# A change to a kernel

A Trainium2 kernel in Tile for eight cores. Each change is traced through the code before it is run; then its result is given, and at the end why.

## The inputs

From the reference program:

~~~python
kernel_name = 'mk_seq_postln_d1_jaxref_r8_7c0e26'
_drawn_inputs = setup_float32
def setup_float32(seed: int=0):
    np.random.seed(seed)
    _w = jnp.asarray
    def _L0_attn_setup():
        import jax, jax.numpy as jnp
        import numpy as np
        B, T, D = (1, 256, 512)
        H, G = (32, 8)
        HD = D // H
        REP = H // G
        KV_DIM = 2 * HD * G
        key = jax.random.key(0)
        k0, k1, k2, k3 = jax.random.split(key, 4)
        x = jax.random.normal(k0, (B, T, D), dtype=jnp.float32)
        Wq = jax.random.normal(k1, (D, D), dtype=jnp.float32) * 0.02
        Wkv = jax.random.normal(k2, (D, KV_DIM), dtype=jnp.float32) * 0.02
        Wo = jax.random.normal(k3, (D, D), dtype=jnp.float32) * 0.02
        bo = jnp.zeros((D,), dtype=jnp.float32)
        return {'x': x, 'Wq': Wq, 'Wkv': Wkv, 'Wo': Wo, 'bo': bo}
    _L0_attn_in = _L0_attn_setup()
    def _L0_ffn_setup():
        import jax, jax.numpy as jnp
        import numpy as np
        B_, S, D_IN, D_OUT = (4, 256, 512, 512)
        N, RANK, ALPHA = (8, 16, 32)
        SCALE = ALPHA / RANK
        key = jax.random.key(0)
        kx, ka, kb, kw, kbias = jax.random.split(key, 5)
        x = jax.random.normal(kx, (B_, S, D_IN), dtype=jnp.float32)
        lora_A = jax.random.normal(ka, (N, RANK, D_IN), dtype=jnp.float32) * (1.0 / np.sqrt(D_IN))
        lora_B = jax.random.normal(kb, (N, D_OUT, RANK), dtype=jnp.float32) * (1.0 / np.sqrt(RANK))
        W = jax.random.normal(kw, (D_OUT, D_IN), dtype=jnp.float32) * (1.0 / np.sqrt(D_IN))
        bias = jax.random.normal(kbias, (D_OUT,), dtype=jnp.float32) * 0.01
        lora_weights = jnp.full((N,), 1.0 / N, dtype=jnp.float32)
        return {'x': x, 'lora_A': lora_A, 'lora_B': lora_B, 'W': W, 'bias': bias, 'lora_weights': lora_weights}
    _L0_ffn_in = _L0_ffn_setup()
    _d = {'L0_attn_x': _L0_attn_in['x'], 'L0_attn_Wq': _L0_attn_in['Wq'], 'L0_attn_Wkv': _L0_attn_in['Wkv'], 'L0_attn_Wo': _L0_attn_in['Wo'], 'L0_attn_bo': _L0_attn_in['bo'], 'L0_ffn_lora_A': _L0_ffn_in['lora_A'], 'L0_ffn_lora_B': _L0_ffn_in['lora_B'], 'L0_ffn_W': _L0_ffn_in['W'], 'L0_ffn_bias': _L0_ffn_in['bias'], 'L0_ffn_lora_weights': _L0_ffn_in['lora_weights']}
    _x0 = _d['L0_attn_x']
    _d['L0_attn_x'] = jax.random.normal(jax.random.fold_in(jax.random.key(0), 1), (1, 1024, 512), dtype=_x0.dtype)
    del _x0
    return _d
def setup_float32(seed=0):
    import zlib
    import numpy as np
    out = dict(_drawn_inputs(seed))
    spreads = {'L0_attn_bo': (0.0, 0.1), 'L0_ffn_lora_weights': (0.125, 0.2)}
    factors = {'L0_attn_Wq': 8.0, 'L0_attn_Wkv': 3.362, 'L0_attn_Wo': 3.759, 'L0_ffn_bias': 8.0}
    for name, (base, spread) in spreads.items():
        noise = np.random.default_rng([zlib.crc32(name.encode()), seed]).standard_normal(out[name].shape)
        drawn = base * np.exp(spread * noise) if base else spread * noise
        out[name] = jnp.asarray(drawn.astype(out[name].dtype))
    for name, factor in factors.items():
        out[name] = (out[name] * factor).astype(out[name].dtype)
    return out
def setup_inputs():
    return {k: jnp.asarray(v).astype(jnp.bfloat16) for k, v in setup_float32(0).items()}
~~~

## The kernel

This version passes the check below.

~~~python
import contextlib
import math
import numpy as np
import ml_dtypes
import concourse.bass as bass
import concourse.tile as tile
from concourse import mybir
from concourse.libnrt import PhysicalAddress, get_dma_mask_from_physical, logical_to_physical_core_id
BF = mybir.dt.bfloat16
F32 = mybir.dt.float32
U32 = mybir.dt.uint32
ACT = mybir.ActivationFunctionType
ALU = mybir.AluOpType
ENG = mybir.EngineType
AX = mybir.AxisListType
EPS = 1e-5
def input_shard_spec():
    return {
        "L0_ffn_W": ("hbm", ("core_a", "core_b")),
        "L0_ffn_lora_A": (None, None, ("core_a", "core_b")),
        "L0_ffn_lora_B": (None, "hbm", None),
    }
def kernel(tc, ins, outs):
    nc = tc.nc
    x = ins["L0_attn_x"]
    wq, wkv, wo, bo = ins["L0_attn_Wq"], ins["L0_attn_Wkv"], ins["L0_attn_Wo"], ins["L0_attn_bo"]
    la, lb, w, bias, lw = (ins["L0_ffn_lora_A"], ins["L0_ffn_lora_B"], ins["L0_ffn_W"],
                           ins["L0_ffn_bias"], ins["L0_ffn_lora_weights"])
    out = outs[0]
    k_, i_ = np.arange(128)[:, None], np.arange(16)[None, :]
    tab_np = np.zeros((8, 128, 22), np.float32)
    for c in range(8):
        tab_np[c, :, :16] = k_ <= 8 * i_ + c
        tab_np[c, :, 16] = (np.arange(128) // 16) % 2 == 0
        tab_np[c, :, 17] = (np.arange(128) // 16) % 2 == 1
        tab_np[c, :, 18 + c % 2] = 1
        if c // 4 == c % 2:
            tab_np[c, :, 20 + c // 2 % 2] = 1
    tab_d = nc.inline_tensor(tab_np.astype(ml_dtypes.bfloat16), name="tab")
    cap_np = np.where(np.arange(512) <= 8 * np.arange(64)[None, :, None] + np.arange(8)[:, None, None], 3e38, -3e38)
    cap_d = nc.inline_tensor(cap_np.astype(ml_dtypes.bfloat16), name="cap")
    gm_d = nc.inline_tensor((np.arange(128)[:, None] // 16 == np.arange(8)).astype(np.float32), name="gm")
    with (
        tc.sbuf_pool(name="const", bufs=1) as cp,
        tc.sbuf_pool(name="xr", bufs=3) as xp,
        tc.sbuf_pool(name="pp", bufs=6) as pp,
        tc.sbuf_pool(name="wk", bufs=2) as wk,
        tc.psum_pool(name="pS", bufs=1) as pS,
        tc.psum_pool(name="pacc", bufs=1) as pacc,
        tc.psum_pool(name="pj", bufs=2) as pj,
        contextlib.ExitStack() as stack,
        tc.manual_schedule(engines={ENG.PE, ENG.Activation, ENG.DVE, ENG.Pool, ENG.SP}),
    ):
        xs = cp.tile([128, 512], BF, name="xs")
        tab = cp.tile([128, 22], BF, name="tab")
        wq_s = cp.tile([128, 4, 512], BF, name="wq_s")
        wkv_s = cp.tile([128, 4, 256], BF, name="wkv_s")
        xa = cp.tile([128, 4, 512], BF, name="xa")
        xo = cp.tile([128, 512], BF, name="xo")
        wo_s = cp.tile([128, 4, 512], BF, name="wo_s")
        w_s = cp.tile([128, 2, 128], BF, name="w_s")
        la_s = cp.tile([128, 128], BF, name="la_s")
        lb_s = cp.tile([128, 2, 8, 16], BF, name="lb_s")
        lw_s = cp.tile([128, 8], BF, name="lw_s")
        bo_s = cp.tile([1, 512], BF, name="bo_s")
        bias_s = cp.tile([1, 512], BF, name="bias_s")
        xr = x[0].rearrange("(kb p) d -> p kb d", p=128)
        xi = x[0].rearrange("(i c) d -> i c d", c=8)
        wq_r = wq.rearrange("(kt p) n -> p kt n", p=128)
        nc.scalar.dma_start(out=wq_s[:, 0:2], in_=wq_r[:, 0:2])
        nc.scalar.dma_start(out=xa[:, 0, :], in_=xr[:, 0, :])
        nc.scalar.preload_act_table_set("natural_log_exp_and_others")
        pid = nc.sync.partition_id()
        nc.sync.dma_start(out=xs[:].unsqueeze(1), in_=xi[:, bass.ds(pid, 1), :])
        nc.sync.dma_start(out=wq_s[:, 2:4], in_=wq_r[:, 2:4])
        nc.sync.dma_start(out=wkv_s[:], in_=wkv.rearrange("(kt p) n -> p kt n", p=128))
        nc.sync.dma_start(out=tab[:].unsqueeze(1), in_=tab_d.rearrange("c k i -> k c i")[:, bass.ds(pid, 1), :])
        nc.sync.dma_start(out=xa[:, 1, :], in_=xr[:, 1, :])
        nc.sync.dma_start(out=xa[:, 2:4, :], in_=xr[:, 2:4, :])
        nc.sync.dma_start(out=xo[:].unsqueeze(1), in_=xr[:, bass.ds(4 + pid // 2, 1), :])
        for ob in range(2):
            nc.sync.dma_start(out=lb_s[:, ob], in_=lb.rearrange("n (ob o) r -> o ob n r", o=128)[:, ob])
        nc.sync.dma_start(out=lw_s[:], in_=lw[:].unsqueeze(0).to_broadcast([128, 8]))
        nc.sync.dma_start(out=la_s[:], in_=la.rearrange("n r d -> (n r) d"))
        nc.sync.dma_start(out=w_s[:], in_=w.rearrange("(ob p) n -> p ob n", p=128))
        wo_v = wo.rearrange("(g r d) n -> r g d n", g=8, r=4)
        for r in range(4):
            nc.sync.dma_start(out=wo_s[:, r, :], in_=wo_v[r])
        nc.sync.dma_start(out=bo_s[:], in_=bo[:].unsqueeze(0))
        nc.sync.dma_start(out=bias_s[:], in_=bias[:].unsqueeze(0))
        zero = cp.tile([128, 512], BF, name="zero")
        vp = cp.tile([128, 8, 8, 32], BF, name="vp")
        oz = cp.tile([128, 2, 32], BF, name="oz")
        row1 = cp.tile([1, 128], BF, name="row1")
        epst = cp.tile([128, 1], F32, name="epst")
        mhalf = cp.tile([64, 1], F32, name="mhalf")
        ocol = cp.tile([128, 2], BF, name="ocol")
        ident = cp.tile([128, 128], BF, name="ident")
        osq = cp.tile([128, 64], BF, name="osq")
        share = cp.tile([128, 384], BF, name="share")
        shares = cp.tile([128, 8, 384], BF, name="shares")
        every = [cp.tile([64, 7, 512], BF, name=f"every{h}") for h in range(2)]
        nc.vector.memset(zero[:], 0.0)
        nc.vector.memset(vp[:].rearrange("p a b c -> p (a b c)").bitcast(U32), 0)
        nc.vector.memset(oz[:], 0.0)
        for e in range(2):
            nc.vector.memset(oz[:, e, 16 * e : 16 * e + 16], 1.0)
        nc.gpsimd.memset(ident[:], 1.0)
        nc.gpsimd.affine_select(out=ident[:], in_=ident[:], compare_op=ALU.is_equal, fill=0.0, base=0,
                                pattern=[[-1, 128]], channel_multiplier=1)
        nc.vector.memset(row1[:], 1.0)
        nc.gpsimd.memset(epst[:], EPS)
        nc.gpsimd.memset(mhalf[:], -0.5)
        nc.vector.memset(ocol[:, 0:1], 1.0 / 512)
        nc.vector.memset(ocol[:, 1:2], -1.0 / 512)
        nc.vector.memset(osq[:], 1.0 / 512)
        cap = cp.tile([64, 512], BF, name="cap")
        gm = cp.tile([128, 8], F32, name="gm")
        nc.sync.dma_start(out=cap[:].unsqueeze(1), in_=cap_d.rearrange("c i k -> i c k")[:, bass.ds(pid, 1), :])
        nc.sync.dma_start(out=gm[:], in_=gm_d[:, :])
        ones = cp.tile([128, 1], BF, name="ones")
        nc.gpsimd.memset(ones[:], 1.0)
        for h in range(2):
            nc.gpsimd.memset(every[h][:].rearrange("p a b -> p (a b)").bitcast(U32), 0)
        S = [pS.tile([128, 3 - s, 512], F32, name=f"S{s}") for s in range(2)]
        acc = pacc.tile([128, 2, 4, 64], F32, name="acc")
        def warm(k):
            for _ in range(k):
                nc.tensor.matmul(acc[:].rearrange("p e r i -> p (e r i)"), lhsT=zero[:, 0:128], rhs=zero[:], start=True, stop=True)
        warm(6)
        xTs = {}
        def transpose_block(key, src, evac, bank=None):
            if bank is None:
                ps = pj.tile([128, 4, 128], BF, name="tp", tag="pj")
            else:
                ps = bank.bitcast(BF)[:, 0:512].rearrange("p (t i) -> p t i", t=4)
            for t in range(4):
                nc.tensor.transpose(ps[:, t, :], src[:, 128 * t : 128 * t + 128], ident[:])
            dst = cp.tile([128, 4, 128], BF, name="xsT") if key == "own" else xp.tile([128, 4, 128], BF, name="xT")
            evac(dst[:], ps[:])
            xTs[key] = dst
        def dve_copy(o, i):
            nc.vector.tensor_copy(o, i)
        def act_copy(o, i):
            nc.scalar.copy(o, i)
        kT = cp.tile([128, 4, 128], BF, name="kT")
        wqr = cp.tile([128, 4, 4, 128], BF, name="wqr")
        wkc = cp.tile([128, 4, 128], BF, name="wkc")
        evod = cp.tile([128, 6], F32, name="evod")
        qT = [cp.tile([128, 4, 128], BF, name=f"qT{p}") for p in range(2)]
        wk_v = wkv_s[:].rearrange("p kt (g two d) -> p kt two g d", g=8, two=2)
        def project_T(kb, bank=None):
            transpose_block(kb, xo[:] if kb == "share" else xa[:, kb, :], dve_copy, bank)
        def values(kbs):
            return vp[:, kbs].rearrange("p m (j e) (x d) -> p m j (e x) d", e=2, d=16)[:, :, :, 0::3, :]
        def project_KV(kb, bank=None):
            if bank is None:
                ps = pj.tile([128, 2, 128], F32, name="kvps", tag="pj")
            else:
                ps = bank[:, 0:256].rearrange("p (a k) -> p a k", a=2)
            for t in range(4):
                nc.tensor.matmul(ps[:, 0, :], lhsT=wkc[:, t, :], rhs=xTs[kb][:, t, :], start=(t == 0), stop=(t == 3),
                                 skip_group_check=True)
            for t in range(4):
                nc.tensor.matmul(ps[:, 1, :], lhsT=xTs[kb][:, t, :], rhs=wk_v[:, t, 1], start=False, stop=(t == 3),
                                 skip_group_check=True)
            if kb == "share":
                kpart = wk.tile([128, 128], F32, name="kpart")
                nc.vector.tensor_scalar(kpart[:], ps[:, 0, :], evod[:, 2:3], None, op0=ALU.mult)
                nc.vector.scalar_tensor_tensor(share[:, 0:128], ps[:, 1, :], evod[:, 3:4], kpart[:], op0=ALU.mult, op1=ALU.add)
                return
            nc.vector.tensor_copy(kT[:, kb, :], ps[:, 0, :])
            nc.vector.tensor_copy(values(slice(kb, kb + 1))[:, 0], ps[:, 1, :].rearrange("p (j e d) -> p j e d", j=4, e=2))
        def project_Q(h, banks=None):
            hs = slice(64 * h, 64 * h + 64)
            for k in range(2):
                bank = banks[k] if banks else pj.tile([128, 512], F32, name="qps", tag="pj")[:]
                qps = bank[:, 0:128].rearrange("p (r i) -> p r i", r=2)
                for r in range(2):
                    for t in range(4):
                        nc.tensor.matmul(qps[:, r], lhsT=wqr[:, t, 2 * k + r, :], rhs=xTs["own"][:, t, hs],
                                         start=(t == 0), stop=(t == 3))
                for e in range(2):
                    o = qT[e][:, 2 * k : 2 * k + 2, hs]
                    if h == 0 and k == 0:
                        nc.scalar.activation(o, qps, ACT.Copy, scale=evod[:, e : e + 1])
                    else:
                        nc.vector.tensor_scalar(o, qps, evod[:, e : e + 1], None, op0=ALU.mult)
        def units(h, *blocks):
            res = []
            for kbs in blocks:
                for j in range(4):
                    parts, col = [], 0
                    for kb in kbs:
                        wi = 64 - max(0, 16 * kb - 64 * h)
                        parts.append((kb, col, wi))
                        col += 8 * wi
                    res.append((h, j, parts, col))
            return res
        rest = units(0, (0,), (1,), (2, 3))
        batches = []
        for later in (units(1, (0,), (1,), (2,), (4,), (5,), (6, 7), (3,)), None):
            while rest:
                k = 1 if len(batches) == 1 else 3 - len(batches) % 2
                batches.append(rest[:k])
                rest = rest[k:]
            if later:
                NA, rest = len(batches), later
        P_of = {}
        def runs(n):
            b = batches[n]
            cuts = [k for k in range(len(b)) if k == 0 or b[k][2] != b[k - 1][2]] + [len(b)]
            return [(a, z - a, b[a][0], b[a][2], b[a][3]) for a, z in zip(cuts, cuts[1:])]
        def keys(kb):
            return kT[:, kb, :] if kb < 4 else shares[:, 2 * (kb - 4), 0:128]
        def spread_values():
            v = shares[:].rearrange("p (m two) f -> p m two f", two=2)[:, :, 1, 0:128]
            for m in range(4):
                nc.vector.tensor_copy(values(slice(4 + m, 5 + m))[:, 0], v[:, m].rearrange("p (j e d) -> p j e d", j=4, e=2))
        def matmuls(n):
            res = []
            for e in range(2):
                for k in range(2):
                    for b, (h, j, parts, width) in enumerate(batches[n]):
                        if k < len(parts):
                            kb, col, wi = parts[k]
                            res.append((b, h, j, e, k, kb, col + 4 * e * wi, wi))
            return res
        def scores(n):
            for b, h, j, e, k, kb, col, wi in matmuls(n):
                nc.tensor.matmul(S[n % 2][:, b, col : col + 4 * wi].rearrange("p (r i) -> p r i", r=4),
                                 lhsT=keys(kb)[32 * j : 32 * j + 32],
                                 rhs=qT[e][32 * j : 32 * j + 32, :, 64 * h + 64 - wi : 64 * h + 64],
                                 start=(e == 0 and k == 0), stop=True, skip_group_check=True)
        def exps(n):
            P = P_of[n] = pp.tile([128, 3, 512], BF, name="P")
            spans = []
            for b, nb, h, parts, width in runs(n):
                if spans and spans[-1][2] == width:
                    spans[-1][1] += nb
                else:
                    spans.append([b, nb, width])
            for b, nb, width in spans:
                nc.scalar.activation(P[:, b : b + nb, 0:width], S[n % 2][:, b : b + nb, 0:width], ACT.Exp, scale=0.25)
        def masks(n):
            for b, nb, h, parts, width in runs(n):
                for kb, col, wi in parts:
                    if kb // 4 == h:
                        P = P_of[n][:, b : b + nb, col : col + 8 * wi].rearrange("p b (g i) -> p b g i", g=8)[:, :, :, 0:16]
                        eng = nc.gpsimd if kb % 4 < 2 else nc.vector
                        eng.tensor_tensor(P, P, tab[:, 0:16].unsqueeze(1).unsqueeze(1).to_broadcast([128, nb, 8, 16]),
                                          op=ALU.mult)
        where = [(n, b) for n, batch in enumerate(batches) for b in range(len(batch))]
        rows = [[(n, b, batches[n][b]) for n, b in where[k : k + 4]] for k in range(0, len(where), 4)]
        def weigh(row):
            parts = rows[row][0][2][2]
            h = rows[row][0][2][0]
            for e in range(2):
                for kb, col, wi in parts:
                    for a in range(2):
                        for n, b, (_, j, _, _) in rows[row]:
                            nc.tensor.matmul(acc[32 * j : 32 * j + 32, a, :, 64 - wi : 64],
                                             lhsT=oz[:, e, :] if a else vp[:, kb, 2 * j + e, :],
                                             rhs=P_of[n][:, b, col + 4 * e * wi : col + 4 * e * wi + 4 * wi].rearrange(
                                                 "p (r i) -> p r i", r=4),
                                             start=(kb == 0 and e == 0 and a == 0), stop=(row == len(rows) - 1),
                                             skip_group_check=True)
        def spin(k):
            for _ in range(k):
                nc.tensor.matmul(S[0][:, 2, :], lhsT=zero[:, 0:128], rhs=zero[:], start=True, stop=True)
        lw2 = cp.tile([128, 8], F32, name="lw2")
        lbs = cp.tile([128, 2, 128], BF, name="lbs")
        idf = cp.tile([128, 2, 128], BF, name="idf")
        bsT = cp.tile([128, 256], BF, name="bsT")
        wsum = cp.tile([128, 4], F32, name="wsum")
        woc = cp.tile([128, 4, 512], BF, name="woc")
        bsum = cp.tile([1, 1], F32, name="bsum")
        boc = cp.tile([1, 512], BF, name="boc")
        nmr = cp.tile([1, 2, 128], BF, name="nmr")
        def scale_lora():
            nc.gpsimd.tensor_scalar(lw2[:], lw_s[:], 2.0, None, op0=ALU.mult)
            for ob in range(2):
                nc.gpsimd.tensor_scalar(idf[:, ob, :], ident[:], evod[:, 4 + ob : 5 + ob], None, op0=ALU.mult)
                nc.gpsimd.tensor_tensor(lbs[:, ob].rearrange("p (n r) -> p n r", n=8), lb_s[:, ob],
                                        lw2[:].unsqueeze(2).to_broadcast([128, 8, 16]), op=ALU.mult)
        def center_wo(r):
            nc.vector.tensor_scalar(woc[:, r, :], wo_s[:, r, :], 1.0 / 512, 0.0, op0=ALU.mult, op1=ALU.add,
                                    accum_out=wsum[:, r : r + 1])
            nc.vector.tensor_scalar(woc[:, r, :], wo_s[:, r, :], wsum[:, r : r + 1], None, op0=ALU.subtract)
        def center_bo():
            nc.vector.tensor_scalar(boc[:], bo_s[:], 1.0 / 512, 0.0, op0=ALU.mult, op1=ALU.add, accum_out=bsum[:])
            nc.vector.tensor_scalar(boc[:], bo_s[:], bsum[:], None, op0=ALU.subtract)
        def lora_T():
            bps = pj.tile([128, 2, 128], BF, name="bps", tag="pj")
            for ob in range(2):
                nc.tensor.transpose(bps[:, ob, :], lbs[:, ob, :], ident[:])
            nc.vector.tensor_copy(bsT[:], bps[:].rearrange("p a b -> p (a b)"))
        def ffn_weight():
            wps = pj.tile([128, 256], F32, name="wps", tag="pj")
            nc.tensor.matmul(wps[:], lhsT=la_s[:], rhs=bsT[:], start=True, stop=False, skip_group_check=True)
            for ob in range(2):
                o = wps[:, 128 * ob : 128 * ob + 128]
                nc.tensor.matmul(o, lhsT=w_s[:, ob, :], rhs=ident[:], start=False, stop=False, skip_group_check=True)
                nc.tensor.matmul(o, lhsT=ident[:], rhs=idf[:, ob, :], start=False, stop=True, skip_group_check=True)
            nc.vector.tensor_copy(share[:, 128:384], wps[:])
        def exchange():
            sem = cc.sems[2]
            inc = cc.remote_dma_broadcast_einops(shares[:], share[:], remote_sem=sem, repeat="R p f -> S p R f")
            cc.wait_inc(sem, inc, acquire=[shares[:]])
        def own_mean():
            mps = pj.tile([1, 128], F32, name="mps", tag="pj")
            for t in range(4):
                nc.tensor.matmul(mps[:], lhsT=ocol[:, 1:2], rhs=xTs["own"][:, t, :], start=(t == 0), stop=(t == 3))
            nc.vector.tensor_copy(nmr[:, 0, :], mps[:])
            nc.vector.tensor_tensor(nmr[:, 1, :], mps[:], nmr[:, 0, :], op=ALU.subtract)
        T = [dict(mine=cp.tile([64, 512], BF, name=f"mine{h}")) for h in range(2)]
        def spare(rows=128):
            return pj.tile([rows, 512], F32, name="tail", tag="pj")[:]
        def collect(h):
            accv = acc[:].rearrange("p a r i -> p a (r i)")
            if h == 0:
                T[0]["sums"] = wk.tile([128, 2, 256], F32, name="sums")
                nc.vector.tensor_copy(T[0]["sums"][:], accv)
                T[0]["sums"] = T[0]["sums"][:]
            else:
                T[1]["sums"] = accv
        def normalise(h):
            sums = T[h]["sums"]
            lnl = wk.tile([128, 256], F32, name="lnl")
            rec = T[h]["rec"] = wk.tile([128, 256], F32, name="rec")
            ctxT = T[h]["ctxT"] = wk.tile([128, 4, 64], BF, name="ctxT")
            nc.scalar.activation(lnl[:], sums[:, 1], ACT.Ln)
            nc.scalar.activation(rec[:], lnl[:], ACT.Exp, scale=-1.0)
            nc.vector.tensor_tensor(ctxT[:].rearrange("p r i -> p (r i)"), sums[:, 0], rec[:], op=ALU.mult)
        def y_at(h, t):
            yp = T[h]["yp"]
            return yp[0][:, 64 * t : 64 * t + 64] if len(yp) == 1 else yp[t // 2][:, 64 * (t % 2) : 64 * (t % 2) + 64]
        def y_start(h, banks=None):
            hs = slice(64 * h, 64 * h + 64)
            T[h]["yp"] = banks or [spare()]
            for t in range(4):
                nc.tensor.matmul(y_at(h, t), lhsT=ident[:], rhs=xTs["own"][:, t, hs], start=(t == 0 or t == 2 and len(T[h]["yp"]) == 2),
                                 stop=False, skip_group_check=True)
            for t in range(4):
                nc.tensor.matmul(y_at(h, t), lhsT=boc[:, 128 * t : 128 * t + 128], rhs=row1[:, 0:64], start=False, stop=False,
                                 skip_group_check=True)
                for a in range(2):
                    nc.tensor.matmul(y_at(h, t), lhsT=row1[:], rhs=nmr[:, a, hs], start=False, stop=False, skip_group_check=True)
        def y_finish(h):
            ctxT, yp = T[h]["ctxT"], T[h]["yp"]
            yT = T[h]["yT"] = wk.tile([128, 256], BF, name="yT")
            sq = T[h]["sq"] = wk.tile([128, 256], BF, name="sq")
            for t in range(4):
                for r in range(4):
                    nc.tensor.matmul(y_at(h, t), lhsT=woc[:, r, 128 * t : 128 * t + 128], rhs=ctxT[:, r, :],
                                     start=False, stop=(r == 3), skip_group_check=True)
            if len(yp) == 1:
                nc.vector.tensor_copy(yT[:], yp[0][:, 0:256])
                nc.vector.tensor_tensor(sq[:], yT[:], yT[:], op=ALU.mult)
            else:
                nc.vector.tensor_copy(yT[:, 0:128], yp[0][:, 0:128])
                nc.vector.tensor_tensor(sq[:, 0:128], yT[:, 0:128], yT[:, 0:128], op=ALU.mult)
                nc.scalar.copy(yT[:, 128:256], yp[1][:, 0:128])
                nc.scalar.activation(sq[:, 128:256], yp[1][:, 0:128], ACT.Square)
        def variance(h, ts=range(4), bank=None):
            sq = T[h]["sq"]
            if ts[0] == 0:
                T[h]["vps"] = spare(64) if bank is None else bank[0:64]
            ps = T[h]["vps"]
            for t in ts:
                nc.tensor.matmul(ps[:, 0:64], lhsT=osq[:], rhs=sq[:, 64 * t : 64 * t + 64], start=(t == 0),
                                 stop=(t == 3), skip_group_check=True)
                nc.tensor.matmul(ps[:, 64:65], lhsT=sq[:, 64 * t : 64 * t + 64], rhs=ocol[:, 0:1], start=False,
                                 stop=(t == 3), skip_group_check=True)
        def variance_rest(h):
            ps = T[h]["vps"]
            lnr = wk.tile([1, 64], F32, name="lnr")
            stdr = T[h]["stdr"] = wk.tile([1, 64], BF, name="stdr")
            eps2 = T[h]["eps2"] = wk.tile([64, 1], F32, name="eps2")
            nc.scalar.activation(lnr[:], ps[0:1, 0:64], ACT.Ln, bias=epst[0:1])
            nc.scalar.activation(stdr[:], lnr[:], ACT.Exp, scale=0.5)
            nc.vector.tensor_scalar(eps2[:], ps[0:64, 64:65], EPS, EPS, op0=ALU.add, op1=ALU.mult)
        def z_on(h, *banks):
            T[h]["z"] = [(512 * k // len(banks), 512 // len(banks), bank[0:64, 0 : 512 // len(banks)]) for k, bank in enumerate(banks)]
        def ffn_main(h, parts=(0,), ts=range(4)):
            yT = T[h]["yT"]
            for lo, n, z in [T[h]["z"][p] for p in parts]:
                for t in ts:
                    nc.tensor.matmul(z, lhsT=yT[:, 64 * t : 64 * t + 64],
                                     rhs=shares[:, 2 * t + lo // 256 : 2 * t + (lo + n) // 256, 128:384], start=(t == 0),
                                     stop=False, skip_group_check=True)
        def ffn_bias(h, parts=(0,)):
            for lo, n, z in [T[h]["z"][p] for p in parts]:
                nc.tensor.matmul(z, lhsT=T[h]["stdr"][:], rhs=bias_s[:, lo : lo + n], start=False, stop=True,
                                 skip_group_check=True)
        def final_stats(h):
            z = T[h]["z"]
            st2 = wk.tile([64, len(z), 6], F32, name=f"st2{len(z)}")
            mv2 = T[h]["mv2"] = wk.tile([64, 2], F32, name="mv2")
            for k, (_, _, zk) in enumerate(z):
                nc.vector.bn_stats(st2[:, k], zk)
            nc.vector.bn_aggr(mv2[:], st2[:])
        def final(h):
            mv2, mine = T[h]["mv2"], T[h]["mine"]
            z = T[h]["z"]
            rs2 = wk.tile([64, 1], F32, name="rs2")
            v2 = wk.tile([64, 1], F32, name="v2")
            if h == 0:
                nc.vector.tensor_scalar(v2[:], mv2[:, 1:2], T[h]["eps2"][:], None, op0=ALU.add)
                nc.gpsimd.tensor_tensor(rs2[:], v2[:], mhalf[:], op=ALU.pow)
            else:
                nc.scalar.activation(v2[:], mv2[:, 1:2], ACT.Ln, bias=T[h]["eps2"][:])
                nc.scalar.activation(rs2[:], v2[:], ACT.Exp, scale=-0.5)
            if len(z) == 2:
                zc = wk.tile([64, 256], F32, name="zc")
                nc.vector.tensor_scalar(zc[:], z[1][2], mv2[:, 0:1], None, op0=ALU.subtract)
                nc.scalar.activation(mine[:, 256:512], zc[:], ACT.Copy, scale=rs2[:])
            lo, n, zk = z[0]
            nc.vector.tensor_scalar(mine[:, 0:n], zk, mv2[:, 0:1], rs2[:], op0=ALU.subtract, op1=ALU.mult)
        def check_sums(h):
            rec = T[h]["rec"]
            junk = wk.tile([128, 256], BF, name="junk")
            cnt = wk.tile([128, 2], F32, name="cnt")
            fit = T[h]["fit"] = wk.tile([128, 2], BF, name="fit")
            nc.vector.tensor_scalar(junk[:], rec[:], math.exp(-60), 0.0, op0=ALU.is_ge, op1=ALU.add, accum_out=cnt[:, 0:1])
            nc.vector.tensor_scalar(junk[:], rec[:], math.exp(60), 0.0, op0=ALU.is_le, op1=ALU.add, accum_out=cnt[:, 1:2])
            nc.vector.tensor_copy(fit[:], cnt[:])
        def count_sums(h):
            ps = T[h]["fits"] = spare(1)[:, 0:2]
            nc.tensor.matmul(ps, lhsT=ones[:], rhs=T[h]["fit"][:], start=True, stop=True)
        def flag_sums(h):
            junk = wk.tile([1, 2], F32, name="junk2")
            cnt = wk.tile([1, 1], F32, name="cntf")
            flag = T[h]["flag"] = wk.tile([1, 1], mybir.dt.int32, name="flag")
            nc.vector.tensor_scalar(junk[:], T[h]["fits"], 1.0, 0.0, op0=ALU.mult, op1=ALU.add, accum_out=cnt[:])
            nc.vector.tensor_scalar(flag[:], cnt[:], 65535.5, None, op0=ALU.is_lt)
        def with_max(h):
            engines = (ENG.PE, ENG.Activation, ENG.DVE, ENG.Pool, ENG.SP)
            unfit = nc.values_load(T[h]["flag"][0:1, 0:1], engines=engines, min_val=0, max_val=1,
                                   skip_runtime_bounds_check_because="the result of a comparison, 0 or 1")
            hs = slice(64 * h, 64 * h + 64)
            nh = 1 + h
            with tc.If(unfit != 0, preferred_fallthrough_block=False, name=f"max{h}"):
                qs = wk.tile([128, 4, 64], BF, name="fq")
                qz = wk.tile([128, 64], BF, name="fz")
                ss = wk.tile([64, 2, 512], F32, name="fs")
                mx = wk.tile([64, 1], F32, name="fm")
                pb = wk.tile([64, 2, 4, 128], BF, name="fp")
                pT = wk.tile([128, 2, 4, 64], BF, name="fpT")
                rl = wk.tile([64, 1], F32, name="fr")
                v2 = wk.tile([64, 32], F32, name="fv")
                cq = wk.tile([64, 4, 128], BF, name="fc")
                sp, tp, bank = S[0][0:64, 0, :], S[1][:, 0, :], S[0][:, 1, :]
                tb = tp.bitcast(BF)[:, 0:512].rearrange("p (a b i) -> p a b i", a=2, b=4)
                nc.vector.tensor_tensor(qs[:], qT[0][:, :, hs], qT[1][:, :, hs], op=ALU.add)
                with tc.For_i(0, 32, name=f"head{h}") as hd:
                    g, r = hd // 4, hd % 4
                    nc.vector.tensor_scalar(qz[:].unsqueeze(1), qs[:, bass.ds(r, 1), :], gm[:, bass.ds(g, 1)], None, op0=ALU.mult)
                    for a in range(nh):
                        rhs = kT[:] if a == 0 else shares[:].rearrange("p (m two) f -> p m two f", two=2)[:, :, 0, 0:128]
                        nc.tensor.matmul(sp, lhsT=qz[:], rhs=rhs, start=True, stop=True)
                        if a == h:
                            nc.vector.tensor_tensor(ss[:, a], sp, cap[:], op=ALU.min)
                        else:
                            nc.vector.tensor_copy(ss[:, a], sp)
                    nc.vector.tensor_reduce(mx[:], ss[:, 0:nh].rearrange("p a k -> p (a k)"), axis=AX.X, op=ALU.max)
                    nc.vector.tensor_scalar(mx[:], mx[:], -0.25, None, op0=ALU.mult)
                    nc.scalar.activation(pb[:, 0:nh].rearrange("p a b k -> p (a b k)"),
                                         ss[:, 0:nh].rearrange("p a k -> p (a k)"), ACT.Exp, scale=0.25, bias=mx[:])
                    for a in range(nh):
                        for b in range(4):
                            nc.tensor.transpose(tb[:, a, b, :], pb[:, a, b, :], ident[0:64, 0:64])
                    nc.vector.tensor_copy(pT[:, 0:nh], tb[:, 0:nh])
                    o = tp[0:64, 256:304]
                    for kb in range(4 * nh):
                        nc.tensor.matmul(o[:, 0:32].unsqueeze(1), lhsT=pT[:, kb // 4, kb % 4, :], rhs=vp[:, kb, bass.ds(g, 1), :],
                                         start=(kb == 0), stop=False, skip_group_check=True)
                        nc.tensor.matmul(o[:, 32:48], lhsT=pT[:, kb // 4, kb % 4, :], rhs=oz[:, 0, 0:16],
                                         start=False, stop=(kb == 4 * nh - 1), skip_group_check=True)
                    nc.vector.reciprocal(rl[:], o[:, 32:33])
                    nc.vector.tensor_scalar(v2[:], o[:, 0:32], rl[:], None, op0=ALU.mult)
                    nc.vector.tensor_tensor(cq[:, bass.ds(r, 1), bass.ds(16 * g, 16)], v2[:, 0:16].unsqueeze(1),
                                            v2[:, 16:32].unsqueeze(1), op=ALU.add)
                ctxT = T[h]["ctxT"] = wk.tile([128, 4, 64], BF, name="ctxT")
                cps = tp.bitcast(BF)[:, 0:256].rearrange("p (r i) -> p r i", r=4)
                for r in range(4):
                    nc.tensor.transpose(cps[:, r, :], cq[:, r, :], ident[0:64, 0:64])
                nc.vector.tensor_copy(ctxT[:], cps)
                y_start(h, [bank])
                y_finish(h)
                variance(h, range(4), tp)
                variance_rest(h)
                z_on(h, sp)
                ffn_main(h)
                ffn_bias(h)
                final_stats(h)
                final(h)
        ov = out[0].rearrange("(h i c) d -> h i c d", h=2, c=8)
        def send(h, cc):
            mine, got, recv = T[h]["mine"], every[h], cc.sems[h]
            for arm in tc.SwitchCoreId([ENG.Pool]):
                rank = arm.logical % 8
                base = arm.logical - rank
                def route(r):
                    src = logical_to_physical_core_id(base + r, arm.node_id_4)
                    dst = logical_to_physical_core_id(base, arm.node_id_4)
                    return PhysicalAddress.from_phys(dst, node_id=arm.pa.node_id), get_dma_mask_from_physical(src, dst)
                if rank == 0:
                    cc.wait_entry_barrier(synchronizes=[every[0][:], every[1][:]])
                    cc.wait_inc(recv, sum(route(r)[1].bit_count() for r in range(1, 8)), acquire=[got[:]])
                else:
                    to, mask = route(rank)
                    cc.remote_dma(got[:, rank - 1, :], mine[:], remote_sem=recv, pid=to.pnc,
                                  routing_id=to.rid, dma_engine_mask=mask)
            nc.sync.dma_start(out=ov[h, :, 0, :], in_=mine[:])
            nc.sync.dma_start(out=ov[h, :, 1:8, :], in_=got[:])
        wq_v = wq_s[:].rearrange("p kt (g r d) -> p kt r g d", g=8, r=4)
        def arrange_q(ks):
            for r in range(4):
                nc.vector.tensor_copy(wqr[:, ks, r].rearrange("p kt (g d) -> p kt g d", g=8), wq_v[:, ks, r])
        N = len(batches)
        arrange_q(slice(0, 2))
        project_T(0)
        transpose_block("own", xs, act_copy)
        arrange_q(slice(2, 4))
        nc.vector.tensor_copy(wkc[:].rearrange("p kt (g d) -> p kt g d", g=8), wk_v[:, :, 0])
        nc.vector.tensor_copy(evod[:], tab[:, 16:22])
        warm(2)
        project_Q(0, [S[0][:, 0, :], S[1][:, 0, :]])
        project_KV(0)
        warm(1)
        scores(0)
        scores(1)
        project_T(1)
        project_T(2)
        project_KV(1)
        project_T(3)
        cc = stack.enter_context(
            tc.collective(replica_groups=[list(range(8))], shared_outs=[every[0][:], every[1][:], shares[:]], sems=3))
        behind = {
            8: [lambda: normalise(0)],
            13: [lambda: variance_rest(0)],
        }
        before = {
            0: [lambda: project_KV(2)],
            2: [lambda: project_Q(1)],
            3: [lambda: project_T("share"), lambda: lora_T()],
            4: [lambda: project_KV("share"), lambda: ffn_weight()],
            5: [lambda: own_mean()],
        }
        after = {
            1: [lambda: scale_lora(), lambda: project_KV(3)],
            4: [lambda: exchange()],
            5: [lambda: center_bo()],
            6: [lambda: center_wo(0)],
            7: [lambda: center_wo(1)],
            8: [lambda: center_wo(2), lambda: center_wo(3)],
            9: [lambda: spread_values(), lambda: y_start(0)],
            10: [lambda: check_sums(0)],
            11: [lambda: y_finish(0), lambda: count_sums(0), lambda: flag_sums(0)],
            12: [lambda: variance(0)],
            13: [lambda: z_on(0, spare()), lambda: ffn_main(0)],
            14: [lambda: ffn_bias(0), lambda: final_stats(0), lambda: final(0)],
            16: [lambda: y_start(1, [S[1][:, 0, :], S[1][:, 1, :]])],
        }
        weighed = {3: [0], 5: [1], 6: [2], 8: [3], 10: [4], 11: [5], 13: [6], 14: [7], 16: [8]}
        for n in range(N):
            exps(n)
            for f in behind.get(n, []):
                f()
            if 1 <= n < N - 1:
                scores(n + 1)
            if n >= 1:
                masks(n - 1)
            for f in before.get(n, []):
                f()
            for row in weighed.get(n, []):
                weigh(row)
                if row == 2:
                    collect(0)
            for f in after.get(n, []):
                f()
        with_max(0)
        send(0, cc)
        masks(N - 1)
        weigh(9)
        collect(1)
        normalise(1)
        spin(4)
        check_sums(1)
        y_finish(1)
        z_on(1, S[0][:, 0, :], spare())
        ffn_main(1, [0], [0, 1])
        variance(1, [0, 1])
        ffn_main(1, [0], [2, 3])
        variance(1, [2, 3])
        variance_rest(1)
        ffn_main(1, [1], [0, 1])
        ffn_bias(1, [0])
        ffn_main(1, [1], [2, 3])
        ffn_bias(1, [1])
        final_stats(1)
        count_sums(1)
        final(1)
        flag_sums(1)
        with_max(1)
        send(1, cc)
~~~

## The check

Each version is built for the chip and then run in the instruction-level simulator with its race detector on. The run must end, and the outputs must be finite and agree with the reference within bounds. A version can fail by a data race, a semaphore race, a deadlock, NaN or inf, wrong values, a read of memory that it has not written, or a refusal by the build. The simulator fills memory that was never written with NaN and refuses most reads of bytes that still belong to an earlier tile. Tile gives a tile its slot at its first write; tiles of one tag take their slots in the order in which the code first writes them, while other ready work may be reordered; a deadlock over slots is found when the kernel is built. The race detector takes semaphore waits and drains, with what follows from them, as order. Queue order serves between TensorE's matmuls and transposes, except in the row-tile case below; on another engine it does not order a compute instruction's write after an earlier compute instruction's read, whatever the distance. It also counts as data races, when nothing orders them, two engines on one PSUM bank and 32-partition quadrant, reads included; two matmuls from different row tiles of one tiling mode into one bank and quadrant; and two Pool instructions in which different Q7 cores both read or both write the same 16 partitions, the cores being counted from each operand's start partition. A wait on an engine's compute instruction covers its earlier compute instructions. Most reads of SBUF or PSUM bytes last written under another tensor's name are refused, padding included.

## Change 1, to the kernel above

~~~diff
--- before.py
+++ after.py
@@ -43,11 +43,11 @@
     with (
         tc.sbuf_pool(name="const", bufs=1) as cp,
         tc.sbuf_pool(name="xr", bufs=3) as xp,
-        tc.sbuf_pool(name="pp", bufs=6) as pp,
+        tc.sbuf_pool(name="pp", bufs=8) as pp,
         tc.sbuf_pool(name="wk", bufs=2) as wk,
         tc.psum_pool(name="pS", bufs=1) as pS,
         tc.psum_pool(name="pacc", bufs=1) as pacc,
-        tc.psum_pool(name="pj", bufs=2) as pj,
+        tc.psum_pool(name="pj", bufs=1) as pj,
         contextlib.ExitStack() as stack,
         tc.manual_schedule(engines={ENG.PE, ENG.Activation, ENG.DVE, ENG.Pool, ENG.SP}),
     ):
@@ -122,7 +122,13 @@
         nc.gpsimd.memset(ones[:], 1.0)
         for h in range(2):
             nc.gpsimd.memset(every[h][:].rearrange("p a b -> p (a b)").bitcast(U32), 0)
-        S = [pS.tile([128, 3 - s, 512], F32, name=f"S{s}") for s in range(2)]
+        S = [pS.tile([128, 2, 512], F32, name=f"S{s}") for s in range(3)]
+        turn = [0]
+        def spare():
+            turn[0] += 1
+            if turn[0] % 2 == 0 and turn[0] < 17:
+                return S[2][:, 0, :]
+            return pj.tile([128, 512], F32, name="spare", tag="pj")[:]
         acc = pacc.tile([128, 2, 4, 64], F32, name="acc")
         def warm(k):
             for _ in range(k):
@@ -130,10 +136,7 @@
         warm(6)
         xTs = {}
         def transpose_block(key, src, evac, bank=None):
-            if bank is None:
-                ps = pj.tile([128, 4, 128], BF, name="tp", tag="pj")
-            else:
-                ps = bank.bitcast(BF)[:, 0:512].rearrange("p (t i) -> p t i", t=4)
+            ps = (spare() if bank is None else bank).bitcast(BF)[:, 0:512].rearrange("p (t i) -> p t i", t=4)
             for t in range(4):
                 nc.tensor.transpose(ps[:, t, :], src[:, 128 * t : 128 * t + 128], ident[:])
             dst = cp.tile([128, 4, 128], BF, name="xsT") if key == "own" else xp.tile([128, 4, 128], BF, name="xT")
@@ -154,10 +157,7 @@
         def values(kbs):
             return vp[:, kbs].rearrange("p m (j e) (x d) -> p m j (e x) d", e=2, d=16)[:, :, :, 0::3, :]
         def project_KV(kb, bank=None):
-            if bank is None:
-                ps = pj.tile([128, 2, 128], F32, name="kvps", tag="pj")
-            else:
-                ps = bank[:, 0:256].rearrange("p (a k) -> p a k", a=2)
+            ps = (spare() if bank is None else bank)[:, 0:256].rearrange("p (a k) -> p a k", a=2)
             for t in range(4):
                 nc.tensor.matmul(ps[:, 0, :], lhsT=wkc[:, t, :], rhs=xTs[kb][:, t, :], start=(t == 0), stop=(t == 3),
                                  skip_group_check=True)
@@ -174,7 +174,7 @@
         def project_Q(h, banks=None):
             hs = slice(64 * h, 64 * h + 64)
             for k in range(2):
-                bank = banks[k] if banks else pj.tile([128, 512], F32, name="qps", tag="pj")[:]
+                bank = banks[k] if banks else spare()
                 qps = bank[:, 0:128].rearrange("p (r i) -> p r i", r=2)
                 for r in range(2):
                     for t in range(4):
@@ -197,15 +197,11 @@
                         col += 8 * wi
                     res.append((h, j, parts, col))
             return res
-        rest = units(0, (0,), (1,), (2, 3))
-        batches = []
-        for later in (units(1, (0,), (1,), (2,), (4,), (5,), (6, 7), (3,)), None):
-            while rest:
-                k = 1 if len(batches) == 1 else 3 - len(batches) % 2
-                batches.append(rest[:k])
-                rest = rest[k:]
-            if later:
-                NA, rest = len(batches), later
+        every_unit = units(0, (0,), (1,), (2, 3)) + units(1, (0,), (1,), (2,), (4,), (5,), (6, 7), (3,))
+        batches = [every_unit[k : k + 2] for k in range(0, len(every_unit), 2)]
+        NA = 6
+        def pair(n):
+            return n % 2 if n < NA else n % 3
         P_of = {}
         def runs(n):
             b = batches[n]
@@ -228,12 +224,12 @@
             return res
         def scores(n):
             for b, h, j, e, k, kb, col, wi in matmuls(n):
-                nc.tensor.matmul(S[n % 2][:, b, col : col + 4 * wi].rearrange("p (r i) -> p r i", r=4),
+                nc.tensor.matmul(S[pair(n)][:, b, col : col + 4 * wi].rearrange("p (r i) -> p r i", r=4),
                                  lhsT=keys(kb)[32 * j : 32 * j + 32],
                                  rhs=qT[e][32 * j : 32 * j + 32, :, 64 * h + 64 - wi : 64 * h + 64],
                                  start=(e == 0 and k == 0), stop=True, skip_group_check=True)
         def exps(n):
-            P = P_of[n] = pp.tile([128, 3, 512], BF, name="P")
+            P = P_of[n] = pp.tile([128, 2, 512], BF, name="P")
             spans = []
             for b, nb, h, parts, width in runs(n):
                 if spans and spans[-1][2] == width:
@@ -241,7 +237,7 @@
                 else:
                     spans.append([b, nb, width])
             for b, nb, width in spans:
-                nc.scalar.activation(P[:, b : b + nb, 0:width], S[n % 2][:, b : b + nb, 0:width], ACT.Exp, scale=0.25)
+                nc.scalar.activation(P[:, b : b + nb, 0:width], S[pair(n)][:, b : b + nb, 0:width], ACT.Exp, scale=0.25)
         def masks(n):
             for b, nb, h, parts, width in runs(n):
                 for kb, col, wi in parts:
@@ -250,8 +246,7 @@
                         eng = nc.gpsimd if kb % 4 < 2 else nc.vector
                         eng.tensor_tensor(P, P, tab[:, 0:16].unsqueeze(1).unsqueeze(1).to_broadcast([128, nb, 8, 16]),
                                           op=ALU.mult)
-        where = [(n, b) for n, batch in enumerate(batches) for b in range(len(batch))]
-        rows = [[(n, b, batches[n][b]) for n, b in where[k : k + 4]] for k in range(0, len(where), 4)]
+        rows = [[(n, b, batches[n][b]) for n in (k, k + 1) for b in range(2)] for k in range(0, len(batches), 2)]
         def weigh(row):
             parts = rows[row][0][2][2]
             h = rows[row][0][2][0]
@@ -265,9 +260,13 @@
                                                  "p (r i) -> p r i", r=4),
                                              start=(kb == 0 and e == 0 and a == 0), stop=(row == len(rows) - 1),
                                              skip_group_check=True)
+        def keep_warm(k=1):
+            for _ in range(k):
+                nc.tensor.matmul(acc[0:32].rearrange("p a r i -> p (a r i)"), lhsT=zero[:, 0:32], rhs=zero[:],
+                                 start=False, stop=False, skip_group_check=True)
         def spin(k):
             for _ in range(k):
-                nc.tensor.matmul(S[0][:, 2, :], lhsT=zero[:, 0:128], rhs=zero[:], start=True, stop=True)
+                nc.tensor.matmul(S[0][:, 1, :], lhsT=zero[:, 0:128], rhs=zero[:], start=True, stop=True)
         lw2 = cp.tile([128, 8], F32, name="lw2")
         lbs = cp.tile([128, 2, 128], BF, name="lbs")
         idf = cp.tile([128, 2, 128], BF, name="idf")
@@ -291,31 +290,29 @@
             nc.vector.tensor_scalar(boc[:], bo_s[:], 1.0 / 512, 0.0, op0=ALU.mult, op1=ALU.add, accum_out=bsum[:])
             nc.vector.tensor_scalar(boc[:], bo_s[:], bsum[:], None, op0=ALU.subtract)
         def lora_T():
-            bps = pj.tile([128, 2, 128], BF, name="bps", tag="pj")
+            bps = spare().bitcast(BF)[:, 0:256].rearrange("p (a b) -> p a b", a=2)
             for ob in range(2):
                 nc.tensor.transpose(bps[:, ob, :], lbs[:, ob, :], ident[:])
-            nc.vector.tensor_copy(bsT[:], bps[:].rearrange("p a b -> p (a b)"))
+            nc.vector.tensor_copy(bsT[:], bps.rearrange("p a b -> p (a b)"))
         def ffn_weight():
-            wps = pj.tile([128, 256], F32, name="wps", tag="pj")
-            nc.tensor.matmul(wps[:], lhsT=la_s[:], rhs=bsT[:], start=True, stop=False, skip_group_check=True)
+            wps = spare()[:, 0:256]
+            nc.tensor.matmul(wps, lhsT=la_s[:], rhs=bsT[:], start=True, stop=False, skip_group_check=True)
             for ob in range(2):
                 o = wps[:, 128 * ob : 128 * ob + 128]
                 nc.tensor.matmul(o, lhsT=w_s[:, ob, :], rhs=ident[:], start=False, stop=False, skip_group_check=True)
                 nc.tensor.matmul(o, lhsT=ident[:], rhs=idf[:, ob, :], start=False, stop=True, skip_group_check=True)
-            nc.vector.tensor_copy(share[:, 128:384], wps[:])
+            nc.vector.tensor_copy(share[:, 128:384], wps)
         def exchange():
             sem = cc.sems[2]
             inc = cc.remote_dma_broadcast_einops(shares[:], share[:], remote_sem=sem, repeat="R p f -> S p R f")
             cc.wait_inc(sem, inc, acquire=[shares[:]])
         def own_mean():
-            mps = pj.tile([1, 128], F32, name="mps", tag="pj")
+            mps = spare()[0:1, 0:128]
             for t in range(4):
-                nc.tensor.matmul(mps[:], lhsT=ocol[:, 1:2], rhs=xTs["own"][:, t, :], start=(t == 0), stop=(t == 3))
-            nc.vector.tensor_copy(nmr[:, 0, :], mps[:])
-            nc.vector.tensor_tensor(nmr[:, 1, :], mps[:], nmr[:, 0, :], op=ALU.subtract)
+                nc.tensor.matmul(mps, lhsT=ocol[:, 1:2], rhs=xTs["own"][:, t, :], start=(t == 0), stop=(t == 3))
+            nc.vector.tensor_copy(nmr[:, 0, :], mps)
+            nc.vector.tensor_tensor(nmr[:, 1, :], mps, nmr[:, 0, :], op=ALU.subtract)
         T = [dict(mine=cp.tile([64, 512], BF, name=f"mine{h}")) for h in range(2)]
-        def spare(rows=128):
-            return pj.tile([rows, 512], F32, name="tail", tag="pj")[:]
         def collect(h):
             accv = acc[:].rearrange("p a r i -> p a (r i)")
             if h == 0:
@@ -365,7 +362,7 @@
         def variance(h, ts=range(4), bank=None):
             sq = T[h]["sq"]
             if ts[0] == 0:
-                T[h]["vps"] = spare(64) if bank is None else bank[0:64]
+                T[h]["vps"] = spare()[0:64] if bank is None else bank[0:64]
             ps = T[h]["vps"]
             for t in ts:
                 nc.tensor.matmul(ps[:, 0:64], lhsT=osq[:], rhs=sq[:, 64 * t : 64 * t + 64], start=(t == 0),
@@ -426,7 +423,7 @@
             nc.vector.tensor_scalar(junk[:], rec[:], math.exp(60), 0.0, op0=ALU.is_le, op1=ALU.add, accum_out=cnt[:, 1:2])
             nc.vector.tensor_copy(fit[:], cnt[:])
         def count_sums(h):
-            ps = T[h]["fits"] = spare(1)[:, 0:2]
+            ps = T[h]["fits"] = spare()[0:1, 0:2]
             nc.tensor.matmul(ps, lhsT=ones[:], rhs=T[h]["fit"][:], start=True, stop=True)
         def flag_sums(h):
             junk = wk.tile([1, 2], F32, name="junk2")
@@ -538,45 +535,51 @@
         cc = stack.enter_context(
             tc.collective(replica_groups=[list(range(8))], shared_outs=[every[0][:], every[1][:], shares[:]], sems=3))
         behind = {
-            8: [lambda: normalise(0)],
+            9: [lambda: normalise(0)],
             13: [lambda: variance_rest(0)],
         }
         before = {
             0: [lambda: project_KV(2)],
+            1: [lambda: project_KV(3)],
             2: [lambda: project_Q(1)],
             3: [lambda: project_T("share"), lambda: lora_T()],
             4: [lambda: project_KV("share"), lambda: ffn_weight()],
             5: [lambda: own_mean()],
+            8: [lambda: y_start(0)],
         }
         after = {
-            1: [lambda: scale_lora(), lambda: project_KV(3)],
+            1: [lambda: scale_lora()],
+            3: [lambda: center_wo(0)],
             4: [lambda: exchange()],
-            5: [lambda: center_bo()],
-            6: [lambda: center_wo(0)],
-            7: [lambda: center_wo(1)],
-            8: [lambda: center_wo(2), lambda: center_wo(3)],
-            9: [lambda: spread_values(), lambda: y_start(0)],
-            10: [lambda: check_sums(0)],
-            11: [lambda: y_finish(0), lambda: count_sums(0), lambda: flag_sums(0)],
+            5: [lambda: center_wo(1), lambda: center_bo()],
+            6: [lambda: center_wo(2)],
+            7: [lambda: center_wo(3)],
+            9: [lambda: spread_values()],
+            10: [lambda: y_finish(0), lambda: check_sums(0)],
+            11: [lambda: count_sums(0), lambda: flag_sums(0)],
             12: [lambda: variance(0)],
             13: [lambda: z_on(0, spare()), lambda: ffn_main(0)],
-            14: [lambda: ffn_bias(0), lambda: final_stats(0), lambda: final(0)],
-            16: [lambda: y_start(1, [S[1][:, 0, :], S[1][:, 1, :]])],
+            14: [lambda: ffn_bias(0), lambda: final_stats(0)],
+            15: [lambda: final(0)],
+            18: [lambda: y_start(1, [spare(), S[2][:, 0, :]])],
         }
-        weighed = {3: [0], 5: [1], 6: [2], 8: [3], 10: [4], 11: [5], 13: [6], 14: [7], 16: [8]}
+        ahead = {n: [n + 1] for n in range(1, NA)}
+        ahead[NA] = [NA + 1, NA + 2]
+        ahead.update({n: [n + 2] for n in range(NA + 1, N - 2)})
+        weighed = {3: 0, 5: 1, 7: 2, 9: 3, 11: 4, 13: 5, 15: 6, 17: 7, 18: 8}
         for n in range(N):
             exps(n)
             for f in behind.get(n, []):
                 f()
-            if 1 <= n < N - 1:
-                scores(n + 1)
+            for m in ahead.get(n, []):
+                scores(m)
             if n >= 1:
                 masks(n - 1)
             for f in before.get(n, []):
                 f()
-            for row in weighed.get(n, []):
-                weigh(row)
-                if row == 2:
+            if n in weighed:
+                weigh(weighed[n])
+                if weighed[n] == 2:
                     collect(0)
             for f in after.get(n, []):
                 f()
@@ -589,9 +592,9 @@
         spin(4)
         check_sums(1)
         y_finish(1)
-        z_on(1, S[0][:, 0, :], spare())
+        z_on(1, S[0][:, 0, :], S[1][:, 0, :])
         ffn_main(1, [0], [0, 1])
-        variance(1, [0, 1])
+        variance(1, [0, 1], S[2][:, 1, :])
         ffn_main(1, [0], [2, 3])
         variance(1, [2, 3])
         variance_rest(1)
~~~

### Trace

1. Hunks in order.
 - `pp` goes from 6 to 8 buffers. `pj` goes from 2 to 1.
 - `S` becomes three tiles of two banks. A new `spare()` alternates between `pj` and `S[2][:, 0, :]` until turn 17.
 - `transpose_block`, `project_KV`, `project_Q`, `lora_T`, `ffn_weight`, `own_mean`, `variance` and `count_sums` take their bank from `spare()`; the old `spare(rows)` goes.
 - Batches become uniform pairs, with `NA = 6` and `pair(n)` choosing the S tile. `P` shrinks to `[128, 2, 512]`, and `rows` is rebuilt.
 - `keep_warm` is defined; `spin` moves to `S[0][:, 1, :]`.
 - The `behind/before/after/weighed` tables change and `ahead` is new.
 - In the tail, `z_on(1)` takes `S[1][:, 0, :]` and `variance(1)` takes `S[2][:, 1, :]`.

2. PSUM space. `S` is 3 tiles × 2 banks = 6, `acc` is 2·4·64 = 512 fp32 = 1 bank, and `pj` is 1. The total is 8, and the Trainium skill's PSUM page gives 8 banks per partition, so it fits exactly. In SBUF, `P` goes from 6 × 3 KiB = 18 KiB to 8 × 2 KiB = 16 KiB, so it shrinks.

3. Batches. Half 0 has 3 blocks × 4 heads-groups = 12 units, giving batches 0–5, which agrees with `NA = 6`. Half 1 has 7 × 4 = 28 units, giving batches 6–19. N = 20. Each block fills exactly two batches, so `rows` has 10 rows, each of one block with j = 0..3. Both units of a batch have one width, so `exps` issues one span over `0:2`, inside the new shape.

4. Which bank does each `spare()` return? Turns in code order: T(0) 1 pj; own 2 S2; KV(0) 3 pj; T(1) 4 S2; T(2) 5 pj; KV(1) 6 S2; T(3) 7 pj; KV(2) 8 S2; KV(3) 9 pj; Q(1) 10 S2 and 11 pj; T(share) 12 S2; `lora_T` 13 pj; KV(share) 14 S2; `ffn_weight` 15 pj; `own_mean` 16 S2 at n=5. `y_start(0)` is 17, `count_sums(0)` 18, `variance(0)` 19, `z_on(0)` 20, `y_start(1)` 21 and `count_sums(1)` 22, all pj through `turn[0] < 17`. Does a score batch share S2 with a turn? The first batch with `pair(n) == 2` is n=8, scored at n=6 by `ahead[NA] = [NA + 1, NA + 2]`. That is after `own_mean` and its two DVE reads at n=5. The uses are disjoint in code order.

5. Can the single `pj` slot deadlock? The risk is a new pj tile written before the last read of the one before it in code.
 - Turns 1–15 are each evacuated inside their own function.
 - Turn 17 is held from n=8 to `y_finish(0)` at n=10, and no turn falls between.
 - Turn 18 is at n=11 and is read by `flag_sums(0)` in the same trip.
 - Turn 19 is at n=12 and is last read by `variance_rest(0)`, in `behind` at n=13.
 - Turn 20 comes in `after` at n=13 and is last read by `final(0)` at n=15.
 - Turn 21 at n=18 is last read in `y_finish(1)`.
 - Turn 22 follows it. The tail's `z_on` and `variance` name S banks, so they take no slot.
 Every release precedes the next first write, so no cycle forms.

6. Score schedule. Batches 0 and 1 are scored before the loop. n=1..5 scores 2..6, n=6 scores 7 and 8, and n=7..17 scores 9..19. Each of the 20 is scored once.
 Overwrite test: at n=5, `scores(6)` goes to tile 0, whose last batch 4 was read by `exps(4)`. At n=6, `scores(7)` goes to tile 1, read by `exps(5)`. At n=7, `scores(9)` goes to tile 0, read by `exps(6)`. At n=17, `scores(19)` goes to tile 1, read by `exps(16)`. All reads come first.

7. Row tiles. The scores have K = 32 at partition 32j, so different j means different row tiles. Within a batch the two j lie in different banks b. Under `n % 3` a bank now sees j changing between batches (batch 6 is j=0,1; batch 9 is j=2,3). Between them stands the ACT read `exps(6)`, which waits for the matmuls of 6 and on which the matmuls of 9 wait. That is a semaphore chain, not queue order, so no collision arises.

8. Are operands ready? `scores(4)` at n=3 needs keys 2 and 3, made by KV(2) at n=0 and KV(3) now in `before` at n=1. `scores(6)` at n=5 needs `project_Q(1)`, done at n=2. `scores(12)` at n=10 reads `shares`, acquired by `exchange()` at n=4. `xT` has 3 slots: T(3) reuses block 0's after KV(0), and T(share) block 1's after KV(1).

9. Weighing. Row r needs batches 2r and 2r+1, masked. Row 0 at n=3 has masks up to 2; row 4 at n=11 needs 8 and 9; row 8 at n=18 needs mask 17, issued just before it in that trip; row 9 follows `masks(19)`. `vp` for kb 4 comes from `spread_values()` at n=9, before row 6 at n=15. `P` slots: `exps(8)` needs P0, freed by row 0 at n=3; `exps(19)` needs P11, freed by row 5 at n=13.
 Does `acc` lose half 0? `collect(0)` is at n=7, and row 3, whose `start` clears the bits, is at n=9. `normalise(0)` at n=9 reads the copy `sums`.

10. LayerNorm pieces. `y_start(0)` at n=8 needs `nmr` (n=5) and `boc` (n=5). `y_finish(0)` at n=10 needs `woc` (n=3, 5, 6, 7) and `ctxT` (n=9). `final(0)` at n=15 follows `final_stats` at n=14.

11. Accumulation bits. In S2 or pj each new use opens with `start=True` or is a transpose. `project_KV` clears the whole bank by its first matmul at M=128, so the value half's `start=False` overwrites, as the Trainium skill states for a zero region. `variance` does likewise at M=64. `y_start(1)` has two banks, and `t == 2` gives the second its start. `.bitcast(BF)` keeps the transposes' output in the input dtype, with even runs starting on words.

12. Tail banks. `y_start(1)` at n=18 uses pj and `S[2][:, 0, :]`, free after `exps(17)`. `with_max(0)` touches only S[0] and S[1], so half 1's open sum survives. `variance(1)` on `S[2][:, 1, :]` and z on `S[0][:, 0, :]` and `S[1][:, 0, :]` come after every exponential; `spin` uses a fourth bank. `variance_rest` reads one bank from ACT and DVE; both reads lie in one Tile tensor, whose same-bank pairs between engines are serialised. `keep_warm` has no caller, so its zero-add never runs.

13. Weighing. No fault was found. The riskiest new access is `S[2][:, 0, :]`, shared by scratch and scores; `turn[0] < 17` and `ahead[NA]` keep it apart. Next is the single `pj` buffer, closed by turn 20 ending at n=15 and by the tail's named banks. The forecast is a pass.

Verdict before the run: it passes the check (chance of passing: 88 in 100).

### Result

The version passed the check.

## Why change 1 passed

A near version deadlocked:

~~~text
concourse.bass_interp.DeadlockException: Deadlock detected!
Tile spare_659 (needed by I-660, InstMatmult from kernel.py::427) is waiting for a slot of tag 'pj' of pool 'pj' (bufs=1); all of that tag's slots are held by spare_638.
If the tiles on a line above must be live at the same time, raise bufs= for their tag or give some of them another tag.
Core 0, ins I-664, InstTensorScalarPtr from kernel.py::432 deadlocked waiting for instruction I-660, InstMatmult from kernel.py::427 to complete in instruction I-664
Core 0, ins I-665, InstTensorScalarPtr from kernel.py::433 deadlocked waiting for instruction I-664, InstTensorScalarPtr from kernel.py::432 to complete in instruction I-665
[cut]
~~~

From that version to this one:

~~~diff
--- before.py
+++ after.py
@@ -556,7 +556,7 @@
             7: [lambda: center_wo(3)],
             9: [lambda: spread_values()],
-            10: [lambda: y_finish(0)],
-            11: [lambda: variance(0), lambda: check_sums(0)],
-            12: [lambda: count_sums(0), lambda: flag_sums(0)],
+            10: [lambda: y_finish(0), lambda: check_sums(0)],
+            11: [lambda: count_sums(0), lambda: flag_sums(0)],
+            12: [lambda: variance(0)],
             13: [lambda: z_on(0, spare()), lambda: ffn_main(0)],
             14: [lambda: ffn_bias(0), lambda: final_stats(0)],
~~~

The easiest place to break was `pj` at `bufs=1`. From turn 17, `spare()` returns only `pj` tiles, because `turn[0] < 17` no longer sends even turns to `S[2][:, 0, :]`. Half 0's scratch tiles must therefore live one after another. Here `count_sums(0)` and `flag_sums(0)` both sit at n=11, so that tile's only reader is issued before `variance(0)` takes the slot at n=12. The variance tile is last read in `variance_rest(0)`, in `behind` at n=13, ahead of `z_on(0, spare())` in `after` at n=13.

The near version put `variance(0)` at n=11 and `count_sums(0)`, `flag_sums(0)` at n=12. The variance tile, likely `spare_638`, was then still held until n=13. The matmul of `count_sums`, likely I-660, waited for its slot. I-664 and I-665, likely the two `tensor_scalar` instructions of `flag_sums`, waited behind it. The release needed `eps2` in `variance_rest(0)`, a later DVE instruction than these two, so the cycle closed. The message states the rule: all of the tag's slots are held. That the table order decides it comes from the code, under `tc.manual_schedule`.

The trace in hindsight. The forecast was right. Step 5 decided it: it lists turns 18, 19 and 20 and sets each last read before the next first write, which is exactly the order the near version broke. The recount agrees: turn 18 is written and read at n=11, turn 19 is written at n=12 and last read at n=13, and turn 20 is first written after that, still at n=13. The 22 turns, 8 PSUM banks, 20 batches and 8 `P` slots also recount as stated. The pass settles the single-slot order and the reuse of `S[2][:, 0, :]` for scores in the simulator; the chip was not run. Step 12's serialisation of the ACT and DVE reads of one bank rests on Tile, not on a printed wait.

To carry over. When a change cuts a PSUM tag to one buffer in a hand-ordered schedule, list that tag's tiles in first-write order and check that each one's last reader, on every engine, is issued before the next tile's first write and before anything that waits on it.
